# A change to a kernel

A Trainium2 kernel in raw Bass. Each change is traced through the code before it is run; then its result is given, and at the end why.

## The inputs

From the reference program:

~~~python
kernel_name = 'mk_conv_seq_d1_conv_nchw256_r2_398f8d'
_drawn_inputs = setup_inputs
def setup_inputs(seed: int=0):
    np.random.seed(seed)
    _w = jnp.asarray
    def _rec_inputs():
        import jax
        import jax.numpy as jnp
        _gk = jax.random.key(seed)
        x = -0.0002928 + 1 * jax.random.normal(jax.random.fold_in(_gk, 1), (4, 128, 32, 32), jnp.float32)
        return x
    x = _rec_inputs()
    def _L0_conv_setup():
        import jax, jax.numpy as jnp
        import numpy as np
        EPS = 1e-05
        N_GROUPS = 4
        key = jax.random.key(seed)
        ks = jax.random.split(key, 4)
        B, C, H, W = (4, 128, 32, 32)
        x = jax.random.normal(ks[0], (B, C, H, W), dtype=jnp.float32)
        gn_gamma = jnp.ones((C,), dtype=jnp.float32)
        gn_beta = jnp.zeros((C,), dtype=jnp.float32)
        w_qkv = jax.random.normal(ks[1], (3 * C, C), dtype=jnp.float32) / np.sqrt(C)
        b_qkv = jnp.zeros((3 * C,), dtype=jnp.float32)
        w_out = jax.random.normal(ks[2], (C, C), dtype=jnp.float32) / np.sqrt(C)
        b_out = jnp.zeros((C,), dtype=jnp.float32)
        return {'x': x, 'gn_gamma': gn_gamma, 'gn_beta': gn_beta, 'w_qkv': w_qkv, 'b_qkv': b_qkv, 'w_out': w_out, 'b_out': b_out}
    _L0_conv_all = _L0_conv_setup()
    _L0_conv_in = {k: v for k, v in _L0_conv_all.items() if k in ('gn_gamma', 'gn_beta', 'w_qkv', 'b_qkv', 'w_out', 'b_out')}
    del _L0_conv_all
    return {'x': x, 'L0_conv_gn_gamma': _L0_conv_in['gn_gamma'], 'L0_conv_gn_beta': _L0_conv_in['gn_beta'], 'L0_conv_w_qkv': _L0_conv_in['w_qkv'], 'L0_conv_b_qkv': _L0_conv_in['b_qkv'], 'L0_conv_w_out': _L0_conv_in['w_out'], 'L0_conv_b_out': _L0_conv_in['b_out']}
def setup_inputs(seed=0):
    import zlib
    import numpy as np
    out = dict(_drawn_inputs(seed))
    spreads = {'L0_conv_gn_gamma': (1.0, 0.2),
     'L0_conv_gn_beta': (0.0, 0.1),
     'L0_conv_b_qkv': (0.0, 0.1),
     'L0_conv_b_out': (0.0, 0.1)}
    factors = {}
    for name, (base, spread) in spreads.items():
        noise = np.random.default_rng([zlib.crc32(name.encode()), seed]).standard_normal(out[name].shape)
        drawn = base * np.exp(spread * noise) if base else spread * noise
        out[name] = jnp.asarray(drawn.astype(out[name].dtype))
    for name, factor in factors.items():
        out[name] = (out[name] * factor).astype(out[name].dtype)
    return out
~~~

## The kernel

This version passes the check below.

~~~python
import concourse.bass as bass
from concourse import mybir
from contextlib import ExitStack
def attention_kernel(nc, x, vectors, weights, out):
    fp32 = mybir.dt.float32
    fp32r = mybir.dt.float32r
    ALU = mybir.AluOpType
    ACT = mybir.ActivationFunctionType
    AX = mybir.AxisListType
    BATCHES, C, H, W = x.shape
    N = H * W
    GROUPS = 4
    CG = C // GROUPS
    EPS = 1e-5
    SCALE = float(C) ** -0.5
    HALF = 512
    HALVES = N // HALF
    BLOCKS = N // 128
    QB = HALF // 128
    KB = HALF // 128
    PAIR = BLOCKS // QB
    PJ = 6
    K0, Q0, K1, Q1, VA, VB = range(PJ)
    RING = 4
    x_v = x.rearrange("b c h w -> b c (h w)")
    out_v = out.rearrange("b c h w -> b c (h w)")
    ctx = ExitStack()
    with ctx:
        def sb(name, shape, dt=fp32):
            return ctx.enter_context(nc.sbuf_tensor(name, shape, dt))
        def ps(name, shape):
            return ctx.enter_context(nc.psum_tensor(name, shape, fp32))
        def sem(name):
            return ctx.enter_context(nc.semaphore(name))
        xs = sb("xs", [C, BATCHES * N])
        vecs = sb("vecs", [C, 6])
        GAMMA, BETA, BQ, BK, BV, BOUT = (vecs[:, i:i + 1] for i in range(6))
        ws = sb("ws", [128, 4, C])
        WQ_T, WK_T, WV, WOUT_T = (ws[:, i, :] for i in range(4))
        blank = sb("blank", [128, 128])
        ident = sb("ident", [128, 128])
        group_mean = sb("group_mean", [128, 128])
        minus_mean = sb("minus_mean", [128, 128])
        minus_half = sb("minus_half", [128, BATCHES])
        centring = sb("centring", [128, 128])
        wq_hi, wq_lo = sb("wq_hi", [C, C], fp32r), sb("wq_lo", [C, C], fp32r)
        wk_hi, wk_lo = sb("wk_hi", [C, C], fp32r), sb("wk_lo", [C, C], fp32r)
        wv_out = sb("wv_out", [C, C])
        bq_scaled = sb("bq_scaled", [C, 1])
        out_bias = sb("out_bias", [C, 1])
        stats = sb("stats", [C, BATCHES * HALVES, 6])
        mean_var = sb("mean_var", [C, BATCHES, 2])
        spread = sb("spread", [C, BATCHES])
        var_eps = sb("var_eps", [C, BATCHES])
        rstd = sb("rstd", [C, BATCHES])
        norm_a = sb("norm_a", [C, BATCHES])
        norm_b = sb("norm_b", [C, BATCHES])
        y = sb("y", [C, N])
        y_hi, y_lo = sb("y_hi", [C, N], fp32r), sb("y_lo", [C, N], fp32r)
        y_keys = sb("y_keys", [C, N])
        q_hi, q_lo = sb("q_hi", [C, N], fp32r), sb("q_lo", [C, N], fp32r)
        k_hi, k_lo = sb("k_hi", [C, 2 * N], fp32r), sb("k_lo", [C, 2 * N], fp32r)
        v_hi, v_lo = sb("v_hi", [128, N], fp32r), sb("v_lo", [128, N], fp32r)
        neg_max = sb("neg_max", [128, BLOCKS])
        row_sum = sb("row_sum", [128, BLOCKS])
        inv_sum = sb("inv_sum", [128, BLOCKS])
        probs = sb("probs", [128, RING, N])
        pt_hi = sb("pt_hi", [128, 2, BLOCKS, HALF], fp32r)
        pt_lo = sb("pt_lo", [128, 2, BLOCKS, HALF], fp32r)
        result = sb("result", [C, 2, HALF])
        scores = ps("scores", [128, 2, N])
        turned = ps("turned", [128, 2, HALF])
        mixed = ps("mixed", [C, HALF])
        projected = ps("projected", [128, HALF])
        FIRST_BANK = (projected, mixed, turned[:, 0, :], turned[:, 1, :])
        DEV, MINUS_MEAN, VARIANCE = 0, 8, 16
        s_x = [sem(f"x_loaded{b}") for b in range(BATCHES)]
        s_x0_right = sem("right_half_of_first_x_loaded")
        s_x1_right = sem("right_half_of_second_x_loaded")
        s_w = sem("weights_loaded")
        s_vecs = sem("vectors_loaded")
        s_blank = sem("blank_made")
        s_const = sem("constants_made")
        s_step = sem("dve_step")
        s_means = sem("channel_means_ready")
        s_gmean = sem("group_means_ready")
        s_spread = sem("channel_spreads_ready")
        s_gvar = sem("group_variances_ready")
        s_var_eps = sem("variance_eps_ready")
        s_rstd = sem("rstd_ready")
        s_norm = sem("norm_ready")
        s_w_hi = sem("weight_heads_ready")
        s_w_lo = sem("weight_tails_ready")
        s_wv = sem("folded_weights_ready")
        s_wv_out = sem("folded_weights_taken")
        s_y = sem("y_ready")
        s_y_0a = sem("first_y_left_half_ready")
        s_y_0b = sem("first_y_right_half_ready")
        s_y_hi_0 = sem("first_y_head_half_ready")
        s_y_lo_0a = sem("first_y_tail_left_half_ready")
        s_y_lo_0b = sem("first_y_tail_right_half_ready")
        s_y_hi = sem("y_head_ready")
        s_y_lo = sem("y_tail_ready")
        s_y_keys = sem("y_keys_ready")
        s_pj = sem("projected_ready")
        s_pj_hi = sem("projection_head_ready")
        s_pj_lo = sem("projection_tail_ready")
        s_scores = sem("scores_ready")
        s_max = sem("max_ready")
        s_exp = sem("exp_ready")
        s_inv = sem("inv_sum_ready")
        s_probs = sem("probs_normalised")
        s_turned = sem("probs_turned")
        s_pt_hi = sem("turned_head_ready")
        s_pt_lo = sem("turned_tail_ready")
        s_mixed = sem("mixed_chunk_done")
        s_result = sem("result_ready")
        s_stored = [sem("stored_even"), sem("stored_odd")]
        s_pool = sem("pool_go")
        block_ctx = ctx.enter_context(nc.Block())
        def wait(eng, s, value):
            if isinstance(value, int) and value <= 0:
                return
            eng.wait_ge(s, value)
        @block_ctx.sync
        def _(sp):
            sp.dma_start(xs[:, 0:HALF], x_v[0, :, 0:HALF]).then_inc(s_x[0], 16)
            sp.dma_start(ws[:, :, :], weights.rearrange("p (t c) -> p t c", t=4)).then_inc(s_w, 16)
            for h in range(HALVES):
                half = slice(h * HALF, (h + 1) * HALF)
                sp.dma_start(xs[:, N + h * HALF:N + (h + 1) * HALF],
                             x_v[1, :, half]).then_inc((s_x[1], s_x1_right)[h], 16)
            for b in range(2, BATCHES):
                sp.dma_start(xs[:, b * N:(b + 1) * N], x_v[b]).then_inc(s_x[b], 16)
            def store(b, g):
                sp.wait_ge(s_result, PAIR_GROUPS * b + g + 1)
                sp.dma_start(out_v[b, :, g * HALF:(g + 1) * HALF] if isinstance(b, int) else
                             out_v[bass.ds(b, 1), :, g * HALF:(g + 1) * HALF].rearrange("b c n -> (b c) n"),
                             result[:, g, :]).then_inc(s_stored[g], 16)
            with sp.Fori(0, BATCHES) as b:
                for g in range(PAIR_GROUPS):
                    store(b, g)
            for g in range(PAIR_GROUPS):
                sp.wait_ge(s_stored[g], 16 * BATCHES)
        @block_ctx.gpsimd
        def _(pool):
            pool.memset(ident[:, :], 0.0).then_inc(s_const, 1)
            pool.memset(group_mean[:, :], 0.0).then_inc(s_const, 1)
            pool.memset(minus_half[:, :], -0.5).then_inc(s_const, 1)
            pool.wait_ge(s_const, 3)
            pool.affine_select(out=ident[:, :], in_=ident[:, :], compare_op=ALU.not_equal, fill=1.0,
                               base=0, pattern=[[-1, 128]], channel_multiplier=1).then_inc(s_const, 1)
            for g in range(GROUPS):
                pool.wait_ge(s_const, 4 + g)
                pool.memset(group_mean[g * CG:(g + 1) * CG, g * CG:(g + 1) * CG], 1.0 / CG).then_inc(s_const, 1)
            pool.wait_ge(s_const, 4 + GROUPS)
            pool.tensor_tensor(centring[:, :], ident[:, :], group_mean[:, :], ALU.subtract).then_inc(s_const, 1)
            pool.tensor_scalar(minus_mean[:, :], group_mean[:, :], -1.0, None, ALU.mult).then_inc(s_const, 1)
            def rstd_of(lo, hi, n):
                pool.wait_ge(s_var_eps, n)
                pool.tensor_tensor(rstd[:, lo:hi], var_eps[:, lo:hi], minus_half[:, lo:hi],
                                   ALU.pow).then_inc(s_rstd, 1)
            def normalised_second():
                pool.wait_ge(s_norm, 2)
                pool.wait_ge(s_y_lo_0a, 1)
                pool.wait_ge(s_y_lo_0b, 1)
                pool.wait_ge(s_y_keys, 1)
                pool.tensor_scalar(y[:, :], xs[:, N:2 * N], norm_a[:, 1:2], norm_b[:, 1:2],
                                   ALU.mult, ALU.add).then_inc(s_y, 1)
            def y_tail(c, h):
                half = slice(h * HALF, (h + 1) * HALF)
                pool.wait_ge(s_y, c)
                pool.wait_ge(s_y_hi, c)
                pool.tensor_tensor(y_lo[:, half], y[:, half], y_hi[:, half].bitcast(fp32),
                                   ALU.subtract).then_inc(s_y_lo, 1)
            def normalise(b, i):
                pool.wait_ge(s_inv, BLOCKS * b + i + 1)
                pool.sem_inc(s_pool, 1)
                pool.tensor_scalar(probs[:, i % RING, :], probs[:, i % RING, :], inv_sum[:, i:i + 1], 1.0,
                                   ALU.mult, ALU.mult).then_inc(s_probs, 1)
            rstd_of(0, 1, 1)
            right = slice(HALF, N)
            pool.wait_ge(s_norm, 1)
            pool.tensor_scalar(y[:, right], xs[:, right], norm_a[:, 0:1], norm_b[:, 0:1],
                               ALU.mult, ALU.add).then_inc(s_y_0b, 1)
            pool.wait_ge(s_y_0b, 1)
            pool.wait_ge(s_y_hi_0, 2)
            pool.tensor_tensor(y_lo[:, right], y[:, right], y_hi[:, right].bitcast(fp32),
                               ALU.subtract).then_inc(s_y_lo_0b, 1)
            rstd_of(1, 2, 2)
            normalise(0, 0)
            normalise(0, 1)
            normalised_second()
            def steps(b, lo, hi, last=False, first=False):
                for i in range(lo, hi):
                    if i == 3 and not first:
                        y_tail(b + 1, 0)
                    if i + 2 < BLOCKS:
                        normalise(b, i + 2)
                    elif not last:
                        normalise(b + 1, i + 2 - BLOCKS)
                    if first and i == 1:
                        y_tail(1, 0)
                        y_tail(1, 1)
                    if first and i == 2:
                        rstd_of(2, BATCHES, 3)
                    if not first and i == 3:
                        y_tail(b + 1, 1)
            steps(0, 0, QB, first=True)
            with pool.Fori(0, BATCHES - 1) as b:
                steps(b, QB, BLOCKS)
                steps(b + 1, 0, QB)
            steps(BATCHES - 1, QB, BLOCKS, last=True)
        @block_ctx.scalar
        def _(act):
            act.dma_start(xs[:, HALF:N], x_v[0, :, HALF:N]).then_inc(s_x0_right, 16)
            act.dma_start(vecs[:, :], vectors).then_inc(s_vecs, 16)
            def y_head(c):
                act.wait_ge(s_y, c)
                act.wait_ge(s_pj, PJ * c - PJ + Q1 + 1)
                act.activation(y_hi[:, :], y[:, :], ACT.Copy).then_inc(s_y_hi, 1)
            def keep_y(c):
                if isinstance(c, int):
                    act.wait_ge(s_y_0a, 1)
                    act.wait_ge(s_y_0b, 1)
                else:
                    act.wait_ge(s_y, c)
                if not isinstance(c, int) or c >= 1:
                    act.wait_ge(s_pj, PJ * c)
                act.activation(y_keys[:, :], y[:, :], ACT.Copy).then_inc(s_y_keys, 1)
            def projection_head(c, p, bank=projected):
                act.wait_ge(s_pj, PJ * c + p + 1)
                bank = bank[:, 0:HALF]
                if p in (K0, K1):
                    half = bass.ds(c % 2 * N + (p - K0) // 2 * HALF, HALF)
                    act.activation(k_hi[:, half], bank, ACT.Identity, bias=BK).then_inc(s_pj_hi, 1)
                elif p in (Q0, Q1):
                    half = bass.ds((p - Q0) // 2 * HALF, HALF)
                    act.activation(q_hi[:, half], bank, ACT.Identity,
                                   bias=bq_scaled[:, :]).then_inc(s_pj_hi, 1)
                else:
                    half = bass.ds((p - VA) * HALF, HALF)
                    act.activation(v_hi[:, half], bank, ACT.Copy).then_inc(s_pj_hi, 1)
            def exponentials(b, i):
                act.wait_ge(s_max, BLOCKS * b + i + 1)
                wait(act, s_turned, 2 * (BLOCKS * b + i - RING + 1))
                act.activation(probs[:, i % RING, :], scores[:, i % 2, :], ACT.Exp,
                               bias=neg_max[:, i:i + 1], accum_out=row_sum[:, i:i + 1]).then_inc(s_exp, 1)
            def turned_heads(b, i):
                g = i // QB
                if i % QB == 0:
                    wait(act, s_mixed, QB * (PAIR_GROUPS * b + g - 1))
                for j in range(2):
                    act.wait_ge(s_turned, 2 * (BLOCKS * b + i) + j + 1)
                    act.activation(pt_hi[:, g, j * KB:(j + 1) * KB, i % QB * 128:(i % QB + 1) * 128],
                                   turned[:, j, :].rearrange("p (k n) -> p k n", k=KB),
                                   ACT.Copy).then_inc(s_pt_hi, 1)
            act.wait_ge(s_w, 16)
            act.activation(wq_hi[:, :], WQ_T, ACT.Copy, scale=SCALE).then_inc(s_w_hi, 1)
            act.activation(wk_hi[:, :], WK_T, ACT.Copy).then_inc(s_w_hi, 1)
            act.wait_ge(s_norm, 1)
            for h in range(HALVES):
                half = slice(h * HALF, (h + 1) * HALF)
                act.activation(y_hi[:, half], xs[:, half], ACT.Identity, scale=norm_a[:, 0:1],
                               bias=norm_b[:, 0:1]).then_inc(s_y_hi_0, 1)
            act.wait_ge(s_w_lo, 3)
            for p in (K0, Q0, K1, Q1):
                projection_head(0, p, FIRST_BANK[p])
            keep_y(0)
            exponentials(0, 0)
            exponentials(0, 1)
            def steps(b, lo, hi, last=False, first=False):
                for i in range(lo, hi):
                    if i == 4:
                        projection_head(b, VB)
                    if i in (5, 6) and not last:
                        projection_head(b + 1, {5: Q0, 6: K1}[i])
                    turned_heads(b, i)
                    if i == 2:
                        projection_head(b, VA)
                    if i in (4, 7) and not last:
                        projection_head(b + 1, {4: K0, 7: Q1}[i])
                    if i + 2 < BLOCKS:
                        exponentials(b, i + 2)
                    elif not last:
                        exponentials(b + 1, i + 2 - BLOCKS)
                    if i == (1 if first else 2):
                        y_head(b + 1)
                    if i == 4 and not last:
                        keep_y(b + 1)
            steps(0, 0, QB, first=True)
            with act.Fori(0, BATCHES - 1) as b:
                steps(b, QB, BLOCKS)
                steps(b + 1, 0, QB)
            steps(BATCHES - 1, QB, BLOCKS, last=True)
        @block_ctx.vector
        def _(dve):
            steps_done = [0]
            def step(ins):
                steps_done[0] += 1
                ins.then_inc(s_step, 1)
            def own_steps():
                dve.wait_ge(s_step, steps_done[0])
            def half_stats(b, h):
                if b > 1:
                    dve.wait_ge(s_x[b], 16)
                else:
                    dve.wait_ge((s_x[b], (s_x0_right, s_x1_right)[b])[h], 16)
                step(dve.bn_stats(stats[:, b * HALVES + h, :],
                                  xs[:, b * N + h * HALF:b * N + (h + 1) * HALF]))
            def channel_stats(lo, hi):
                own_steps()
                for b in range(lo, hi):
                    mm = dve.bn_aggr(mean_var[:, b, :], stats[:, b * HALVES:(b + 1) * HALVES, :]
                                     .rearrange("p a k -> p (a k)"))
                    mm.then_inc(s_means, 1)
            def channel_spreads(lo, hi, matmuls, sums):
                dve.wait_ge(s_gmean, matmuls)
                for b in range(lo, hi):
                    deviation = sums[:, DEV + b:DEV + b + 1]
                    mm = dve.scalar_tensor_tensor(out=spread[:, b:b + 1], in0=deviation, scalar=deviation,
                                                  in1=mean_var[:, b, 1:2], op0=ALU.mult, op1=ALU.add)
                    mm.then_inc(s_spread, 1)
            def variances(lo, hi, n, sums):
                dve.wait_ge(s_gvar, n)
                dve.tensor_scalar(var_eps[:, lo:hi], sums[:, VARIANCE + lo:VARIANCE + hi], EPS, None,
                                  ALU.add).then_inc(s_var_eps, 1)
            def coefficients(lo, hi, n, minus_means):
                dve.wait_ge(s_rstd, n)
                dve.wait_ge(s_gmean, 2 * n)
                step(dve.tensor_scalar(norm_a[:, lo:hi], rstd[:, lo:hi], GAMMA, None, ALU.mult))
                own_steps()
                for b in range(lo, hi):
                    mm = dve.scalar_tensor_tensor(out=norm_b[:, b:b + 1], in0=minus_means[:, MINUS_MEAN + b:MINUS_MEAN + b + 1], scalar=norm_a[:, b:b + 1],
                                                  in1=BETA, op0=ALU.mult, op1=ALU.add)
                    if b == hi - 1:
                        mm.then_inc(s_norm, 1)
                    else:
                        step(mm)
            def normalised(c, source):
                dve.wait_ge(s_y_lo, HALVES * (c - 1))
                dve.wait_ge(s_y_keys, c)
                dve.tensor_scalar(y[:, :], xs[:, bass.ds(source * N, N)], norm_a[:, bass.ds(source, 1)],
                                  norm_b[:, bass.ds(source, 1)], ALU.mult, ALU.add).then_inc(s_y, 1)
            def projection_tail(c, p, bank=projected):
                dve.wait_ge(s_pj_hi, PJ * c + p + 1)
                bank = bank[:, 0:HALF]
                if p in (K0, K1):
                    half = bass.ds(c % 2 * N + (p - K0) // 2 * HALF, HALF)
                    dve.scalar_tensor_tensor(out=k_lo[:, half], in0=bank, scalar=BK,
                                             in1=k_hi[:, half].bitcast(fp32), op0=ALU.add,
                                             op1=ALU.subtract).then_inc(s_pj_lo, 1)
                elif p in (Q0, Q1):
                    half = bass.ds((p - Q0) // 2 * HALF, HALF)
                    dve.scalar_tensor_tensor(out=q_lo[:, half], in0=bank, scalar=bq_scaled[:, :],
                                             in1=q_hi[:, half].bitcast(fp32), op0=ALU.add,
                                             op1=ALU.subtract).then_inc(s_pj_lo, 1)
                else:
                    half = bass.ds((p - VA) * HALF, HALF)
                    dve.tensor_tensor(v_lo[:, half], bank, v_hi[:, half].bitcast(fp32),
                                      ALU.subtract).then_inc(s_pj_lo, 1)
            def maximum(b, i):
                dve.wait_ge(s_scores, BLOCKS * b + i + 1)
                dve.tensor_reduce(neg_max[:, i:i + 1], scores[:, i % 2, :], AX.X, ALU.max,
                                  negate=True).then_inc(s_max, 1)
            def inverse_sum(b, i):
                dve.wait_ge(s_exp, BLOCKS * b + i + 1)
                dve.reciprocal(inv_sum[:, i:i + 1], row_sum[:, i:i + 1]).then_inc(s_inv, 1)
            def turned_tails(b, i):
                g = i // QB
                for j in range(2):
                    dve.wait_ge(s_pt_hi, 2 * (BLOCKS * b + i) + j + 1)
                    at = (slice(None), g, slice(j * KB, (j + 1) * KB), slice(i % QB * 128, (i % QB + 1) * 128))
                    dve.tensor_tensor(pt_lo[at], turned[:, j, :].rearrange("p (k n) -> p k n", k=KB),
                                      pt_hi[at].bitcast(fp32), ALU.subtract).then_inc(s_pt_lo, 1)
            def results(b, g, bank=mixed):
                group = PAIR_GROUPS * b + g
                dve.wait_ge(s_mixed, QB * (group + 1))
                if not isinstance(b, int) or b >= 1:
                    dve.wait_ge(s_stored[g], 16 * b)
                dve.scalar_tensor_tensor(out=result[:, g, :], in0=bank[:, :], scalar=out_bias[:, :],
                                         in1=xs[:, bass.ds(b * N + g * HALF, HALF)], op0=ALU.add,
                                         op1=ALU.add).then_inc(s_result, 1)
            dve.memset(blank[:, :], 0.0).then_inc(s_blank, 1)
            half_stats(0, 0)
            half_stats(0, 1)
            channel_stats(0, 1)
            channel_spreads(0, 1, 1, projected)
            dve.wait_ge(s_w_hi, 1)
            dve.scalar_tensor_tensor(out=wq_lo[:, :], in0=WQ_T, scalar=SCALE,
                                     in1=wq_hi[:, :].bitcast(fp32), op0=ALU.mult,
                                     op1=ALU.subtract).then_inc(s_w_lo, 1)
            half_stats(1, 0)
            variances(0, 1, 1, projected)
            dve.wait_ge(s_w_hi, 2)
            dve.tensor_tensor(wk_lo[:, :], WK_T, wk_hi[:, :].bitcast(fp32),
                              ALU.subtract).then_inc(s_w_lo, 1)
            half_stats(1, 1)
            dve.wait_ge(s_vecs, 16)
            coefficients(0, 1, 1, mixed)
            left = slice(0, HALF)
            dve.wait_ge(s_norm, 1)
            dve.tensor_scalar(y[:, left], xs[:, left], norm_a[:, 0:1], norm_b[:, 0:1],
                              ALU.mult, ALU.add).then_inc(s_y_0a, 1)
            dve.tensor_scalar(bq_scaled[:, :], BQ, SCALE, None, ALU.mult).then_inc(s_w_lo, 1)
            dve.wait_ge(s_y_0a, 1)
            dve.wait_ge(s_y_hi_0, 1)
            dve.tensor_tensor(y_lo[:, left], y[:, left], y_hi[:, left].bitcast(fp32),
                              ALU.subtract).then_inc(s_y_lo_0a, 1)
            dve.wait_ge(s_wv, 1)
            dve.tensor_copy(wv_out[:, :], scores[:, 1, 0:C]).then_inc(s_wv_out, 1)
            dve.tensor_tensor(out_bias[:, :], scores[:, 1, C:C + 1], BOUT, ALU.add).then_inc(s_wv_out, 1)
            channel_stats(1, 2)
            half_stats(2, 0)
            half_stats(2, 1)
            projection_tail(0, K0, FIRST_BANK[K0])
            projection_tail(0, Q0, FIRST_BANK[Q0])
            projection_tail(0, K1, FIRST_BANK[K1])
            channel_spreads(1, 2, 4, mixed)
            maximum(0, 0)
            maximum(0, 1)
            variances(1, 2, 2, mixed)
            inverse_sum(0, 0)
            projection_tail(0, Q1, FIRST_BANK[Q1])
            inverse_sum(0, 1)
            half_stats(3, 0)
            coefficients(1, 2, 2, mixed)
            def steps(b, lo, hi, last=False, first=False):
                for i in range(lo, hi):
                    ahead = (b, i + 2) if i + 2 < BLOCKS else (b + 1, i + 2 - BLOCKS)
                    if i == 4:
                        projection_tail(b, VB)
                    if i == 6 and not last:
                        projection_tail(b + 1, K1)
                        turned_tails(b, i)
                    if i + 2 < BLOCKS or not last:
                        maximum(*ahead)
                    if i == 5 and not last:
                        projection_tail(b + 1, Q0)
                    if i != 6 or last:
                        turned_tails(b, i)
                    if i == 2:
                        projection_tail(b, VA)
                    if i == 4 and not last:
                        projection_tail(b + 1, K0)
                    if i + 2 < BLOCKS or not last:
                        inverse_sum(*ahead)
                    if i == 7:
                        results(b, 0)
                    if i == 7 and not last:
                        projection_tail(b + 1, Q1)
                    if first and i == 0:
                        half_stats(3, 1)
                        channel_stats(2, BATCHES)
                    if first and i == 1:
                        channel_spreads(2, BATCHES, 6, mixed)
                    if first and i == 2:
                        variances(2, BATCHES, 3, mixed)
                    if first and i == 3:
                        coefficients(2, BATCHES, 3, mixed)
                    if i == 2 and not first:
                        normalised(b + 1, (b + 1) % BATCHES)
                    if i == 3 and not first:
                        results(b - 1, 1)
            steps(0, 0, QB, first=True)
            with dve.Fori(0, BATCHES - 1) as b:
                steps(b, QB, BLOCKS)
                steps(b + 1, 0, QB)
            steps(BATCHES - 1, QB, BLOCKS, last=True)
            results(BATCHES - 1, 1, projected)
        @block_ctx.tensor
        def _(pe):
            def minus_group_means(lo, hi, minus_means):
                pe.matmul(minus_means[:, MINUS_MEAN + lo:MINUS_MEAN + hi], minus_mean[:, :],
                          mean_var[:, lo:hi, 0], start=True, stop=True).then_inc(s_gmean, 1)
            def group_means(lo, hi, sums, minus_means=None):
                pe.wait_ge(s_means, hi)
                pe.matmul(sums[:, DEV + lo:DEV + hi], centring[:, :], mean_var[:, lo:hi, 0],
                          start=True, stop=True).then_inc(s_gmean, 1)
                if minus_means is not None:
                    minus_group_means(lo, hi, minus_means)
            def group_variances(lo, hi, sums):
                pe.wait_ge(s_spread, hi)
                pe.matmul(sums[:, VARIANCE + lo:VARIANCE + hi], group_mean[:, :], spread[:, lo:hi],
                          start=True, stop=True).then_inc(s_gvar, 1)
            def split_product(to, w_hi, w_lo, m_hi, m_lo):
                pe.matmul(to, w_hi, m_hi, start=True, stop=False)
                pe.matmul(to, w_hi, m_lo, start=False, stop=False)
                return pe.matmul(to, w_lo, m_hi, start=False, stop=True)
            def projection(c, p, bank=projected):
                if bank is projected:
                    wait(pe, s_pj_lo, PJ * c + p)
                if p in (K0, K1):
                    pe.wait_ge(s_y_lo, HALVES * (c - 1) + p // 2 + 1)
                if p in (K0, K1, Q0, Q1):
                    h = p // 2
                    w_hi, w_lo = (wk_hi, wk_lo) if p in (K0, K1) else (wq_hi, wq_lo)
                    half = slice(h * HALF, (h + 1) * HALF)
                    mm = split_product(bank[:, 0:HALF], w_hi[:, :], w_lo[:, :], y_hi[:, half], y_lo[:, half])
                else:
                    if p == VA:
                        pe.wait_ge(s_y_keys, c + 1)
                    for j in range(KB):
                        key = ((p - VA) * KB + j) * 128
                        mm = pe.matmul(projected[:, j * 128:(j + 1) * 128], y_keys[:, key:key + 128],
                                       wv_out[:, :], start=True, stop=True)
                mm.then_inc(s_pj, 1)
            def block_scores(b, i):
                if i == 0:
                    pe.wait_ge(s_pj_lo, PJ * b + K1 + 1)
                if i == QB:
                    pe.wait_ge(s_pj_lo, PJ * b + Q1 + 1)
                wait(pe, s_exp, BLOCKS * b + i - 1)
                query = slice(i * 128, (i + 1) * 128)
                keys = [bass.ds(b % 2 * N + h * HALF, HALF) for h in range(HALVES)]
                to = [scores[:, i % 2, h * HALF:(h + 1) * HALF] for h in range(HALVES)]
                for h in range(HALVES):
                    pe.matmul(to[h], q_hi[:, query], k_hi[:, keys[h]], start=True, stop=False)
                    pe.matmul(to[h], q_hi[:, query], k_lo[:, keys[h]], start=False, stop=False)
                for h in range(HALVES):
                    mm = pe.matmul(to[h], q_lo[:, query], k_hi[:, keys[h]], start=False, stop=True)
                mm.then_inc(s_scores, 1)
            def turn(b, i):
                pe.wait_ge(s_probs, BLOCKS * b + i + 1)
                for j in range(2):
                    wait(pe, s_pt_lo, 2 * (BLOCKS * b + i - 1) + j + 1)
                    for k in range(KB):
                        key = (j * KB + k) * 128
                        mm = pe.transpose(turned[:, j, k * 128:(k + 1) * 128],
                                          probs[:, i % RING, key:key + 128], ident[:, :])
                    mm.then_inc(s_turned, 1)
            def mix(b, g, chunk, bank=mixed):
                group = PAIR_GROUPS * b + g
                if chunk == 0 and bank is mixed:
                    wait(pe, s_result, group)
                    if not isinstance(b, int):
                        pe.wait_ge(s_norm, 3)
                if chunk % 2 == 0:
                    pe.wait_ge(s_pt_lo, 2 * (QB * group + QB - 1) + chunk // 2 + 1)
                    if g == 0:
                        pe.wait_ge(s_pj_lo, PJ * b + (VA, VB)[chunk // 2] + 1)
                for k in range(PAIR * chunk, PAIR * (chunk + 1)):
                    channels = slice(k * 128, (k + 1) * 128)
                    pe.matmul(bank[:, :], v_hi[:, channels], pt_hi[:, g, k, :], start=(k == 0), stop=False)
                    pe.matmul(bank[:, :], v_hi[:, channels], pt_lo[:, g, k, :], start=False, stop=False)
                    mm = pe.matmul(bank[:, :], v_lo[:, channels], pt_hi[:, g, k, :], start=False,
                                   stop=(k == BLOCKS - 1))
                mm.then_inc(s_mixed, 1)
            def keep_warm(count):
                for _ in range(count):
                    pe.matmul(scores[:, 0, 0:128], blank[:, :], blank[:, :], start=True, stop=True)
            pe.wait_ge(s_blank, 1)
            keep_warm(WARM[0])
            pe.wait_ge(s_const, 6 + GROUPS)
            group_means(0, 1, projected)
            keep_warm(WARM[1])
            group_variances(0, 1, projected)
            minus_group_means(0, 1, mixed)
            pe.wait_ge(s_w, 16)
            pe.wait_ge(s_vecs, 16)
            pe.matmul(scores[:, 1, 0:C], WV, WOUT_T, start=True, stop=True)
            pe.matmul(scores[:, 1, C:C + 1], WOUT_T, BV, start=True, stop=True).then_inc(s_wv, 1)
            keep_warm(WARM[2])
            pe.wait_ge(s_norm, 1)
            pe.wait_ge(s_w_lo, 2)
            halves = [slice(h * HALF, (h + 1) * HALF) for h in range(HALVES)]
            to = [bank[:, 0:HALF] for bank in FIRST_BANK]
            def head_products(p, w_hi, w_lo):
                pe.matmul(to[p], w_hi[:, :], y_hi[:, halves[p // 2]], start=True, stop=False)
                pe.matmul(to[p], w_lo[:, :], y_hi[:, halves[p // 2]], start=False, stop=False)
            def tail_product(p, w_hi):
                pe.matmul(to[p], w_hi[:, :], y_lo[:, halves[p // 2]], start=False, stop=True).then_inc(s_pj, 1)
            pe.wait_ge(s_y_hi_0, 1)
            head_products(K0, wk_hi, wk_lo)
            head_products(Q0, wq_hi, wq_lo)
            pe.wait_ge(s_y_lo_0a, 1)
            tail_product(K0, wk_hi)
            tail_product(Q0, wq_hi)
            pe.wait_ge(s_y_hi_0, 2)
            head_products(K1, wk_hi, wk_lo)
            pe.wait_ge(s_y_lo_0b, 1)
            tail_product(K1, wk_hi)
            head_products(Q1, wq_hi, wq_lo)
            tail_product(Q1, wq_hi)
            to = [scores[:, 0, half] for half in halves]
            query = slice(0, 128)
            pe.wait_ge(s_pj_hi, Q0 + 1)
            pe.matmul(to[0], q_hi[:, query], k_hi[:, halves[0]], start=True, stop=False)
            pe.wait_ge(s_pj_lo, K0 + 1)
            pe.matmul(to[0], q_hi[:, query], k_lo[:, halves[0]], start=False, stop=False)
            pe.wait_ge(s_pj_hi, K1 + 1)
            pe.matmul(to[1], q_hi[:, query], k_hi[:, halves[1]], start=True, stop=False)
            pe.wait_ge(s_pj_lo, Q0 + 1)
            pe.matmul(to[0], q_lo[:, query], k_hi[:, halves[0]], start=False, stop=True)
            pe.matmul(to[1], q_lo[:, query], k_hi[:, halves[1]], start=False, stop=False)
            group_means(1, 2, mixed, mixed)
            pe.wait_ge(s_pj_lo, K1 + 1)
            pe.matmul(to[1], q_hi[:, query], k_lo[:, halves[1]], start=False, stop=True).then_inc(s_scores, 1)
            pe.wait_ge(s_wv_out, 2)
            block_scores(0, 1)
            group_variances(1, 2, mixed)
            def steps(b, lo, hi, last=False, first=False):
                for i in range(lo, hi):
                    scored = (b, i + 2) if i + 2 < BLOCKS else (b + 1, i + 2 - BLOCKS)
                    ahead = i + 2 < BLOCKS or not last
                    if i == 6 and not last:
                        projection(b + 1, K1)
                    elif ahead:
                        block_scores(*scored)
                    if i == 5 and not last:
                        projection(b + 1, Q0)
                    if first and i == 0:
                        pe.wait_ge(s_pj_lo, Q1 + 1)
                    turn(b, i)
                    if first and i == 1:
                        pe.wait_ge(s_norm, 2)
                        group_means(2, BATCHES, mixed, mixed)
                    if first and i == 2:
                        group_variances(2, BATCHES, mixed)
                    if i == 2:
                        projection(b, VA)
                    if i in (4, 7) and not last:
                        projection(b + 1, {4: K0, 7: Q1}[i])
                    if i >= QB:
                        mix(b, 0, i - QB)
                    elif not first:
                        mix(b - 1, 1, i)
                    if i == 6 and ahead:
                        block_scores(*scored)
                    if i == 3:
                        projection(b, VB)
            steps(0, 0, QB, first=True)
            with pe.Fori(0, BATCHES - 1) as b:
                steps(b, QB, BLOCKS)
                steps(b + 1, 0, QB)
            steps(BATCHES - 1, QB, BLOCKS, last=True)
            for chunk in range(QB):
                mix(BATCHES - 1, 1, chunk, projected)
WARM = (10, 2, 6)
PAIR_GROUPS = 2
_N = 'L0_conv_'
def kernel(**inputs):
    import numpy as _np
    import concourse.bacc as _bacc
    from concourse import mybir as _mybir
    from concourse.bass_utils import run_bass_kernel_spmd as _run
    x = _np.ascontiguousarray(inputs['x'])
    c = x.shape[1]
    wq, wk, wv = _np.asarray(inputs[_N + 'w_qkv']).reshape(3, c, c)
    bq, bk, bv = _np.asarray(inputs[_N + 'b_qkv']).reshape(3, c)
    vectors = _np.ascontiguousarray(_np.stack(
        [inputs[_N + 'gn_gamma'], inputs[_N + 'gn_beta'], bq, bk, bv, inputs[_N + 'b_out']], axis=1))
    weights = _np.ascontiguousarray(_np.concatenate(
        [wq.T, wk.T, wv, _np.asarray(inputs[_N + 'w_out']).T], axis=1))
    nc = _bacc.Bacc("TRN2", target_bir_lowering=False, num_devices=1)
    arrays, args = {}, []
    for name, a in (("x", x), ("vectors", vectors), ("weights", weights)):
        arrays[f"in_{name}_dram"] = a
        args.append(nc.dram_tensor(f"in_{name}_dram", a.shape, _mybir.dt.from_np(a.dtype), kind="ExternalInput").ap())
    args.append(nc.dram_tensor("out_0_dram", x.shape, _mybir.dt.float32, kind="ExternalOutput").ap())
    attention_kernel(nc, *args)
    r = _run(nc, [arrays], core_ids=[0])
    return r.results[0]["out_0_dram"]
~~~

## The check

Each version is built for the chip and then run in the instruction-level simulator with its race detector on. The run must end, and the outputs must be finite and agree with the reference within bounds. A version can fail by a data race, a semaphore race, a deadlock, NaN or inf, wrong values, a read of memory that it has not written, or a refusal by the build. The simulator fills memory that was never written with NaN and refuses most reads of bytes that still belong to an earlier tile.

## Change 1, to the kernel above

~~~diff
--- before.py
+++ after.py
@@ -271,13 +271,11 @@
             exponentials(0, 1)
             def steps(b, lo, hi, last=False, first=False):
                 for i in range(lo, hi):
-                    if i == 4:
-                        projection_head(b, VB)
                     if i in (5, 6) and not last:
                         projection_head(b + 1, {5: Q0, 6: K1}[i])
                     turned_heads(b, i)
-                    if i == 2:
-                        projection_head(b, VA)
+                    if i in (2, 3):
+                        projection_head(b, {2: VA, 3: VB}[i])
                     if i in (4, 7) and not last:
                         projection_head(b + 1, {4: K0, 7: Q1}[i])
                     if i + 2 < BLOCKS:
@@ -428,8 +426,6 @@
             def steps(b, lo, hi, last=False, first=False):
                 for i in range(lo, hi):
                     ahead = (b, i + 2) if i + 2 < BLOCKS else (b + 1, i + 2 - BLOCKS)
-                    if i == 4:
-                        projection_tail(b, VB)
                     if i == 6 and not last:
                         projection_tail(b + 1, K1)
                         turned_tails(b, i)
@@ -443,10 +439,10 @@
                         projection_tail(b, VA)
                     if i == 4 and not last:
                         projection_tail(b + 1, K0)
+                    if i == 7:
+                        results(b, 0)
                     if i + 2 < BLOCKS or not last:
                         inverse_sum(*ahead)
-                    if i == 7:
-                        results(b, 0)
                     if i == 7 and not last:
                         projection_tail(b + 1, Q1)
                     if first and i == 0:
@@ -460,6 +456,8 @@
                         coefficients(2, BATCHES, 3, mixed)
                     if i == 2 and not first:
                         normalised(b + 1, (b + 1) % BATCHES)
+                    if i == 3:
+                        projection_tail(b, VB)
                     if i == 3 and not first:
                         results(b - 1, 1)
             steps(0, 0, QB, first=True)
@@ -617,8 +615,8 @@
                         group_means(2, BATCHES, mixed, mixed)
                     if first and i == 2:
                         group_variances(2, BATCHES, mixed)
-                    if i == 2:
-                        projection(b, VA)
+                    if i in (2, 3):
+                        projection(b, {2: VA, 3: VB}[i])
                     if i in (4, 7) and not last:
                         projection(b + 1, {4: K0, 7: Q1}[i])
                     if i >= QB:
@@ -627,8 +625,6 @@
                         mix(b - 1, 1, i)
                     if i == 6 and ahead:
                         block_scores(*scored)
-                    if i == 3:
-                        projection(b, VB)
             steps(0, 0, QB, first=True)
             with pe.Fori(0, BATCHES - 1) as b:
                 steps(b, QB, BLOCKS)
~~~

### Trace

1. Hunks in order.
 - ACT `steps`: `projection_head(b, VB)` moves from the top of i=4 to after `turned_heads(b, 3)`, before `exponentials(b, 5)`. Touches bank `projected`, `v_hi[:, 512:1024]`, s_pj, s_pj_hi.
 - DVE `steps`: `projection_tail(b, VB)` leaves the top of i=4; touches `projected`, `v_lo`, s_pj_lo.
 - DVE i=7: `results(b, 0)` now precedes `inverse_sum(*ahead)`. Touches `mixed`, `result[:, 0]`, s_mixed, s_result, s_inv.
 - DVE i=3: `projection_tail(b, VB)` added after `inverse_sum(b, 5)` and `coefficients`, before `results(b-1, 1)`.
 - PE: `projection(b, VB)` moves from the end of i=3 to before `mix(b-1, 1, 3)`.

2. PE, VB at i=3. Its waits: `wait(pe, s_pj_lo, PJ*c + p)` with p=VB=5, so 6b+5: the tail of VA. That tail is issued on DVE at i=2 after `turned_tails(b, 2)`. It needs s_pj_hi 6b+5, from the ACT head of VA at i=2, which needs s_pj 6b+5 from PE at i=2. All precede PE's i=3. y_keys was awaited at VA with `s_y_keys >= c+1`; VB has no own wait, but PE is in order behind it. Next y_keys writer: `keep_y(c)` waits s_pj 6c, which VB reaches. Closed.

3. DVE at i=3, b≥1: VB tail comes before `results(b-1, 1)`. The tail needs the ACT head, which needs PE VB, which precedes mix chunk 3. `results(b-1,1)` needs mix chunk 3. No cycle: PE VB waits only on the VA tail, earlier on DVE. ACT's VB head follows `turned_heads(b,3)`, needing turn(b,3), which PE issues before VB. Turn needs probs(b,3) normalised and s_pt_lo of block 2, both earlier.

4. Does v_hi/v_lo get overwritten while mix(b-1,1,3) still reads it? For b≥1, VA and VB of batch b write `v_hi[:, half]` at i=2 and i=3, while mix(b-1,1,i) for chunks 0..3 runs at i=0..3. Chunk c reads k = 2c, 2c+1 (PAIR=2), channels 256c to 256c+255. VA writes columns 0:512, read by chunks 0 and 1, issued on PE at i=0,1, before projection VA at i=2. PE completes matmuls in order, so the VA s_pj orders those reads first.
 VB writes columns 512:1024, read by chunks 2 and 3. Chunk 3 is issued at i=3. Before the change VB followed `mix(b-1,1,3)`, so s_pj for VB proved chunk 3 done. Now VB precedes chunk 3. The ACT head waits only `s_pj >= 6b+6`, then writes `v_hi[:, 512:1024]`.

5. Is another wait ordering it? ACT in i=3 before the head: `turned_heads(b,3)` waits s_turned, from turn(b,3), issued before the VB projection, thus before chunk 3. The s_mixed wait at `i % QB == 0` occurs at i=0 (value 4(2b-1), chunks of (b-1,0)) and i=4; neither covers chunk 3 of (b-1,1) at i=3. DVE's tail waits s_pj_hi only; `results(b-1,1)` with its s_mixed wait follows it. So ACT's write of v_hi and DVE's write of v_lo are unordered with the PE's six matmuls of chunk 3, k=6,7, channels 768:1024.

6. Does timing matter? PE chunk 3 has chunk//2=1, and chunk%2=1 means no wait: it starts directly after VB. Six 512-column fp32r matmuls take over a microsecond, whereas the ACT head begins once VB's increment lands. The overlap is real; the writes overlap bytes still to be read, and a detector of unordered accesses reports it anyway.

7. Batch 0, first=True: i=3 has no mix (`elif not first`), so VB has no reader ahead of it. The fault first arises at steps(b+1, 0, QB) in the loop's first trip, batch 1, where mix(0,1,3) reads v.

8. Remaining: `results(b,0)` before `inverse_sum` at i=7. It waits s_mixed 4(2b+1), from mix(b,0,3) at PE i=7. PE i=7 before that: `block_scores(b+1,1)` waits s_exp 8(b+1), exp (b+1,0) from ACT; `turn(b,7)` needs probs 7, inverse 7 issued at DVE i=5; projection Q1 waits K1 tail at DVE i=6. `mix` chunk 3 has no wait. Nothing needs inverse (b+1,1) first, so no cycle. At last, inverse_sum is skipped.
 `projected` at i=4: K0 waits s_pj_lo 6(b+1), the VB tail, still issued earlier. s_stored is unaffected.

9. Weighing: one fault, the write-after-read on `v_hi` and `v_lo` columns 768:1024 between `mix(b-1,1,3)` and VB's head and tail, present on every trip from batch 1 on. No deadlock precedes it. Wrong values could follow, but the race detector should report first. Forecast: data race.

Verdict before the run: it fails with a data race (chance of passing: 4 in 100).

### Result

The version failed with a data race.

~~~text
RaceCondition: Single-core race (core 0)
WRITE(v_hi) without proper synchronization with prior op READ(v_hi) which is PE instruction #293, but this WRITE is only synchronized with PE instructions through #291.
Prior Instruction I-1458 :  PE Matmult out=[dt.float32@mixed_set:[[512, 128], [1, 512]]] in=[dt.float32r@pt_lo_set+7168:[[8192, 128], [1, 512]], dt.float32r@v_hi_set+768:[[1024, 128], [1, 128]]] start_tensor_calc=False stop_tensor_calc=False tile_size=(128, 128) tile_position=(0, 0) 
Current Instruction I-482 : ACT Activation wait:S[projected_ready]>=R[Activation_tmp_479] out=[dt.float32r@v_hi_set+512:[[1024, 128], [1, 512]]] in=[dt.float32@projected_set:[[512, 128], [1, 512]], 0, 1, 0] func=ActivationFunctionType.Copy  update:S[projection_head_ready]++1
~~~

## Trying a fix

Steps 4 and 5 found this fault. The prior read, `v_hi_set+768` with `pt_lo_set+7168` (4096 + 6 * 512), is `k=6` of `mix(b - 1, 1, 3)`, PE #293. ACT's VB head writes from `v_hi_set+512`, covered only through #291. PE must issue VB after chunk 3.

~~~diff
--- before.py
+++ after.py
@@ -616,6 +616,6 @@
                     if first and i == 2:
                         group_variances(2, BATCHES, mixed)
-                    if i in (2, 3):
-                        projection(b, {2: VA, 3: VB}[i])
+                    if i == 2:
+                        projection(b, VA)
                     if i in (4, 7) and not last:
                         projection(b + 1, {4: K0, 7: Q1}[i])
@@ -624,4 +624,6 @@
                     elif not first:
                         mix(b - 1, 1, i)
+                    if i == 3:
+                        projection(b, VB)
                     if i == 6 and ahead:
                         block_scores(*scored)
~~~

VB's `s_pj` increment again follows chunk 3 in PE order, so it covers the reads of both `v_hi` and `v_lo` before ACT's head and DVE's tail. The earlier head and tail and the moved `results(b, 0)` stay. Counts are unchanged. The risk is a wait cycle, but chunk 3 has no wait of its own and chunk 2 needs only the previous batch's `s_pt_lo`, so nothing behind VB is awaited. Chance of passing: 95 in 100.

The patched version passed the check.

The run passed, which bears out the cause and the forecast; the patched version was not run on a chip. The patch is a cure: it orders chunk 3's reads before the writes of both `v_hi` and `v_lo`. The "must" above is too strong: by the code, a wait of ACT for `s_mixed` at 8b before the VB head would order the same reads, and that was not run. It gives up only the PE hunk, so VB no longer runs ahead of `mix(b - 1, 1, 3)`. The moved ACT and DVE lines stay and passed with it, none of them tested alone.

## Why change 1 failed

A semaphore increment covers only the work that completes before it. The Trainium skill's PSUM page states that matmuls start and complete in program order, so an increment on a matmul issued behind chunk 3 also proves its reads done. Before the change VB stood behind that chunk, and its increment alone protected `v_hi` from ACT's head. DVE's tail into `v_lo` then also stood behind `results(b - 1, 1)` and its `s_mixed` wait, and the change moved it ahead of both; in the patched version VB's increment, through ACT's head, protects `v_lo` too. The skill's architecture page calls unsynchronised concurrent access to one memory a real hazard, so a chip would be exposed; not run.

The trace in hindsight. The trace's forecast was right, and steps 4 and 5 decided it.

Step 8 is false where it says that s_exp 8(b+1) is "exp (b+1,0) from ACT". The 8(b+1)th increment is exponential (b, 7), the last user of `scores[:, 1, :]`. Its conclusion of no cycle is unaffected.

Step 6's "over a microsecond" is an estimate that no run measured. The race on `v_lo` rests on the code, since the message names `v_hi` alone; the patched version closes both, because VB there follows the mix.

To carry over. When work that increments a semaphore is moved earlier on its queue, check which earlier accesses the increment had also proved finished at the old position, because the engines that wait for it may wait on nothing else before they write the same bytes.
